# A change to a kernel

A Trainium2 kernel in Tile for eight cores. Each change is traced through the code before it is run; then its result is given, and at the end why.

## The inputs

From the reference program:

~~~python
kernel_name = 'mk_adaln_ffn_d1_seqx_r4_39654d'
~~~

The reference program's inputs, by name, type and shape, before any split over the cores:

~~~text
x: bfloat16 [64, 64, 1024]
cond_128: bfloat16 [64, 128]
fside_S_0: bfloat16 [64]
L0_cond_weight: bfloat16 [64, 16, 9]
L0_cond_c_weight: bfloat16 [64, 128]
L0_ffn_kernel: bfloat16 [1024, 1024]
L0_ffn_bias: bfloat16 [1024]
~~~

## The kernel

This version passes the check below.

~~~python
import concourse.bass as bass
from concourse import mybir
from concourse.libnrt import (
    PhysicalAddress,
    get_dma_mask_from_physical,
    logical_to_physical_core_id,
)
from concourse.masks import make_identity
F32 = mybir.dt.float32
BF16 = mybir.dt.bfloat16
F16 = mybir.dt.float16
I16 = mybir.dt.int16
ALU = mybir.AluOpType
ACTF = mybir.ActivationFunctionType
AX = mybir.AxisListType
ENG = mybir.EngineType
POOL, SP = ENG.Pool, ENG.SP
TINY = 1e-30
MAGIC = 1536.0
BIG = 12582912.0
ONES = 1.001937866210938
NT = 4
ARRIVE = [1, 2, 4, 6, 3, 5, 7]
W = 1032
def input_shard_spec():
    eight = ("core_a", "core_b", "hbm")
    return {
        "x": (eight, None, None),
        "cond_128": (eight, None),
        "L0_ffn_kernel": (None, eight),
    }
def kernel(tc, ins, outs):
    nc = tc.nc
    with (
        tc.sbuf_pool(name="const", bufs=1) as cp,
        tc.sbuf_pool(name="work", bufs=2) as wp,
        tc.psum_pool(name="ps", bufs=1) as pp,
    ):
        every = cp.tile([128, 8, 1024], BF16, name="every")
        recv = cp.tile([128, NT, 8, 1024], BF16, name="recv")
        with tc.collective(
            replica_groups=[list(range(8))],
            shared_outs=[every[:], recv[:]],
            sems=1 + NT * len(ARRIVE),
        ) as cc:
            with tc.manual_schedule(engines={ENG.PE, ENG.DVE, ENG.Activation, POOL, SP}):
                body(tc, nc, cc, cp, wp, pp, every, recv, ins, outs[0])
def body(tc, nc, cc, cp, wp, pp, every, recv, ins, out):
    x, cond, fside = ins["x"], ins["cond_128"], ins["fside_S_0"]
    w, cw = ins["L0_cond_weight"], ins["L0_cond_c_weight"]
    ker, fb = ins["L0_ffn_kernel"], ins["L0_ffn_bias"]
    PE, DVE, ACT, PL = nc.tensor, nc.vector, nc.scalar, nc.gpsimd
    def t_(shape, dt, name):
        return cp.tile(shape, dt, name=name)
    k8 = t_([128, 8, 128], BF16, "k8")
    kv = ker[:, :].rearrange("(p t) f -> p t f", t=8)
    fbr = t_([128, 8], BF16, "fbr")
    fbx = t_([33, 1024], BF16, "fbx")
    wn = t_([64, 144], BF16, "wn")
    cwn = t_([64, 128], BF16, "cwn")
    condn = t_([8, 128], BF16, "condn")
    fs = t_([1, 64], BF16, "fs")
    nc.sync.dma_start(out=k8[:], in_=kv)
    magic = t_([128, 1], F32, "magic")
    DVE.memset(magic[:], MAGIC)
    big = t_([33, 1], F32, "big")
    DVE.memset(big[:], BIG)
    warm = t_([128, 1], F32, "warm")
    ACT.activation(warm[:], magic[:], ACTF.Identity, bias=magic[:])
    ACT.dma_start(out=wn[:], in_=w[:, :, :].rearrange("o c k -> o (c k)"))
    ACT.dma_start(out=cwn[:], in_=cw[:, :])
    ACT.dma_start(out=condn[:], in_=cond[:, :])
    xd = [t_([98, 4, W], BF16, f"xd{i}") for i in range(NT)]
    xn = [t_([128, 1024], BF16, f"xn{i}") for i in range(NT)]
    def pads(i, eng):
        eng.memset(xd[i][0:96, :, 0:4], 0.0)
        eng.memset(xd[i][0:96, :, 1026:W], 0.0)
    def ones_rows(i, eng=None):
        (eng or PL).memset(xd[i][96:98, :, :].rearrange("p b l -> p (b l)").bitcast(F32), ONES)
    def load_x(i):
        src = x[2 * i : 2 * i + 2, :, :].rearrange("n (g c) l -> c (n g) l", c=32)
        for s in range(3):
            nc.sync.dma_start(out=xd[i][32 * s : 32 * s + 32, :, 4 - s : 1028 - s], in_=src)
    def load_xn(i):
        nc.sync.dma_start(out=xn[i][:], in_=x[2 * i : 2 * i + 2, :, :].rearrange("n c l -> (n c) l"))
    def half_tiles(name, shape, dt):
        return [pp.tile(shape, dt, name=f"{name}{h}", tag=f"half{h}", bufs=3) for h in range(2)]
    def flip_tiles(name, shape, dt):
        return [pp.tile(shape, dt, name=f"{name}{h}", tag=f"flip{h}") for h in range(2)]
    def keep_clock(tile, n):
        for _ in range(n):
            PE.matmul(tile[:], lhsT=zeros[:, 0:128], rhs=zeros[:], start=True, stop=True)
    pads(0, DVE)
    pads(1, DVE)
    load_x(0)
    ACT.dma_start(out=fs[:], in_=fside[:].unsqueeze(0))
    ACT.dma_start(out=fbr[:], in_=fb[:].rearrange("(p j) -> p j", j=8))
    ACT.dma_start(out=fbx[:], in_=fb[:].unsqueeze(0).broadcast_to([33, 1024]))
    load_x(1)
    zeros = t_([128, 512], BF16, "zeros")
    DVE.memset(zeros[:], 0.0)
    c0 = half_tiles("c", [128, 512], F32)
    keep_clock(c0[0], 4)
    identb = t_([128, 128], BF16, "identb")
    make_identity(nc, identb[:])
    mm = t_([128, 1], F32, "mm")
    PL.tensor_copy(mm[:], identb[:, 97:98])
    nm = t_([128, 1], F32, "nm")
    PL.tensor_scalar(nm[:], mm[:], -2.0, 1.0, op0=ALU.mult, op1=ALU.add)
    identh = t_([128, 128], F16, "identh")
    PL.tensor_copy(identh[:], identb[:])
    one2 = t_([1, 2], BF16, "one2")
    PL.memset(one2[:], 1.0)
    ones_rows(1, DVE)
    mask = t_([64, 2], F32, "mask")
    DVE.tensor_reduce(
        mask[:],
        identb[0:64, 0:64].rearrange("p (a g c) -> p g a c", a=2, g=2),
        axis=AX.XY,
        op=ALU.add,
    )
    wk = t_([64, 9, 2, 16], BF16, "wk")
    wv = wn[:].rearrange("o (c k) -> o k c", k=9)
    for g in range(2):
        PL.tensor_scalar(wk[:, :, g, :], wv, mask[:, g : g + 1], None, op0=ALU.mult)
    ones_rows(0)
    def half_max(am, h, half, axis):
        DVE.tensor_reduce(am[:, h : h + 1], half, axis=axis, op=ALU.max, apply_absolute_value=True)
    def scales(am, scale, inverse):
        DVE.tensor_scalar(am[:, 0:1], am[:, 0:1], TINY, 1.0 / 127.0, op0=ALU.max, op1=ALU.mult)
        DVE.tensor_scalar(scale[:], am[:, 1:2], 1.0 / 127.0, am[:, 0:1], op0=ALU.mult, op1=ALU.max)
        DVE.reciprocal(inverse[:], scale[:])
    kps = flip_tiles("kps", [128, 4, 128], BF16)
    for t in range(8):
        PE.transpose(kps[t // 4][:, t % 4, :], k8[:, t, :], identb[:])
    cps = pp.tile([128, 72], BF16, name="cps", tag="half1", bufs=3)
    PE.transpose(cps[:, 0:64], cwn[:], identb[0:64, 0:64])
    keep_clock(c0[0], 2)
    PE.transpose(cps[:, 64:72], condn[:], identb[0:8, 0:8])
    ksc = t_([128, 1], F32, "ksc")
    kin = t_([128, 1], F32, "kin")
    kam = t_([128, 2], F32, "kam")
    half_max(kam, 0, kps[0][:], AX.XY)
    half_max(kam, 1, kps[1][:], AX.XY)
    scales(kam, ksc, kin)
    k16 = [t_([128, 4, 128], F16, f"k16{h}") for h in range(2)]
    kq = [t_([128, 4, 128], BF16, f"kq{h}") for h in range(2)]
    mine = t_([128, 1024], BF16, "mine")
    cwt = t_([128, 64], BF16, "cwt")
    ct2 = t_([128, 8, 2], BF16, "ct2")
    fa = t_([128, 1], F32, "fa")
    fax = t_([128, 33], BF16, "fax")
    ACT.activation(k16[0][:], kps[0][:], ACTF.Identity, bias=magic[:], scale=kin[:])
    DVE.tensor_scalar(k16[1][:], kps[1][:], kin[:], MAGIC, op0=ALU.mult, op1=ALU.add)
    DVE.tensor_reduce(fa[:], fbr[:], axis=AX.X, op=ALU.max, apply_absolute_value=True)
    PL.tensor_copy(fax[:], fa[:].broadcast_to([128, 33]))
    DVE.tensor_scalar(kq[1][:], k16[1][:], -MAGIC, ksc[:], op0=ALU.add, op1=ALU.mult)
    DVE.tensor_scalar(kq[0][:], k16[0][:], -MAGIC, ksc[:], op0=ALU.add, op1=ALU.mult)
    ws01 = t_([96, 2, 64], BF16, "ws01")
    ws2 = t_([98, 8, 64], BF16, "ws2")
    ACT.copy(cwt[:], cps[:, 0:64])
    ACT.copy(ct2[:], cps[:, 64:72].unsqueeze(2).broadcast_to([128, 8, 2]))
    wps = pp.tile([128, 3, 64], BF16, name="wps", tag="half0", bufs=3)
    for j in range(3):
        PE.transpose(
            wps[0:96, j, :],
            wk[:, 3 * j : 3 * j + 3, :, :].rearrange("o k g c -> o (k g c)"),
            identb[0:64, 0:64],
        )
    ACT.copy(ws01[:], wps[0:96, 0:2, :])
    keep_clock(c0[0], 3)
    fps = pp.tile([33, 128], F32, name="fps", tag="flip1")
    PE.matmul(fps[:], lhsT=fax[:], rhs=identb[:], start=True, stop=True)
    kps2 = half_tiles("kps2", [128, 4, 128], BF16)
    for h in (1, 0):
        for t in range(4):
            PE.transpose(kps2[h][:, t, :], kq[h][:, t, :], identb[:])
    ACT.copy(mine[:, 512:1024], kps2[1][:].rearrange("p t f -> p (t f)"))
    DVE.tensor_copy(mine[:, 0:512], kps2[0][:].rearrange("p t f -> p (t f)"))
    inc = cc.remote_dma_broadcast_einops(every[:], mine[:], remote_sem=cc.sems[0], repeat="R p f -> S p R f")
    fam = t_([33, 1], F32, "fam")
    fsc = t_([33, 1], F32, "fsc")
    fin = t_([33, 1], F32, "fin")
    DVE.tensor_reduce(fam[:], fps[:], axis=AX.X, op=ALU.max)
    DVE.tensor_copy(ws2[0:96, 0:4, :], wps[0:96, 2:3, :].broadcast_to([96, 4, 64]))
    DVE.tensor_scalar(fsc[:], fam[:], TINY, 1.0 / 32767.0, op0=ALU.max, op1=ALU.mult)
    DVE.reciprocal(fin[:], fsc[:])
    bps = pp.tile([128, 8, 64], F32, name="bps", tag="flip0")
    PE.matmul(
        bps[96:98, :, :],
        lhsT=one2[:],
        rhs=fs[:].unsqueeze(1).broadcast_to([1, 8, 64]),
        start=True,
        stop=False,
    )
    for n in range(8):
        PE.matmul(bps[96:98, n, :], lhsT=ct2[:, n, :], rhs=cwt[:], start=False, stop=n == 7)
    bhi = t_([98, 8, 64], BF16, "bhi")
    def context_bias(a, b):
        r, n = slice(96, 98), slice(a, b)
        ACT.activation(bhi[r, n, :], bps[r, n, :], ACTF.Copy, scale=nm[r])
        DVE.scalar_tensor_tensor(ws2[r, n, :], bps[r, n, :], mm[r], bhi[r, n, :], op0=ALU.mult, op1=ALU.add)
    context_bias(0, 4)
    PL.tensor_copy(ws2[0:96, 4:8, :], ws2[0:96, 0:4, :])
    bq = t_([33, 1024], F32, "bq")
    bqx = t_([33, 1024], BF16, "bqx")
    ACT.activation(bq[:], fbx[:], ACTF.Identity, bias=big[:], scale=fin[:])
    pads(2, PL)
    pads(3, PL)
    PL.tensor_scalar(bq[:], bq[:], -BIG, fsc[:], op0=ALU.add, op1=ALU.mult)
    rows = [t_([128, 33], BF16, f"rows{i}") for i in range(NT)]
    for i in range(NT):
        PL.memset(rows[i][:], 0.0)
    cps_, xam, xsc, xinv, t16, xqT, il = {}, {}, {}, {}, {}, {}, {}
    def conv(i, c=None):
        c = c or half_tiles("c", [128, 512], F32)
        for h, j in ((0, 0), (0, 1), (1, 0), (1, 1), (0, 2), (1, 2)):
            s = 512 * h + 3 * j
            for b in range(2):
                for g in range(2):
                    p = 64 * b + 32 * g
                    gs = slice(32 * g, 32 * g + 32)
                    k = 96 if j < 2 else 98
                    PE.matmul(
                        c[h][p : p + 32, :],
                        lhsT=ws01[:, j, gs] if j < 2 else ws2[:, 2 * i + b, gs],
                        rhs=xd[i][0:k, 2 * b + g, s : s + 512],
                        start=j == 0,
                        stop=j == 2,
                    )
        cps_[i] = c
        xam[i] = t_([128, 2], F32, f"xam{i}")
        xsc[i] = t_([128, 1], F32, f"xsc{i}")
        xinv[i] = t_([128, 1], F32, f"xinv{i}")
    def conv_max(i, h):
        half_max(xam[i], h, cps_[i][h][:], AX.X)
    def conv_scales(i):
        scales(xam[i], xsc[i], xinv[i])
        b3 = rows[i]
        DVE.tensor_copy(b3[:, 0:33:32], xinv[i][:].broadcast_to([128, 2]))
        DVE.tensor_tensor(b3[:, 1:2], xinv[i][:], b3[:, 0:1], op=ALU.subtract)
        il[i] = b3
    def conv_quant(i):
        t = t_([128, 128, 8], F16, f"t16_{i}")
        for h in range(2):
            ACT.activation(
                t[:, 64 * h : 64 * h + 64, :].rearrange("r p t -> r (p t)"),
                cps_[i][h][:],
                ACTF.Identity,
                bias=magic[:],
                scale=xinv[i][:],
            )
        t16[i] = t
    tps = {}
    def flip(i):
        tps[i] = flip_tiles("xtp", [128, 5, 128], F16)
        xqT[i] = [t_([128, 4, 128], BF16, f"xqT{i}_{h}") for h in range(2)]
        for t in range(8):
            PE.transpose(tps[i][t // 4][:, t % 4, :], t16[i][:, :, t], identh[:])
        PE.transpose(tps[i][1][0:33, 4, :].bitcast(BF16), il[i][:], identb[:])
    def inv_rows(i, eng):
        row = t_([33, 128], BF16, f"il{i}")
        src = tps[i][1][0:33, 4, :].bitcast(BF16)
        if eng is ACT:
            ACT.copy(row[:], src)
        else:
            eng.tensor_copy(row[:], src)
        il[i] = row
    def unflip(i, h, eng):
        if eng is ACT:
            ACT.activation(xqT[i][h][:], tps[i][h][:, 0:4, :], ACTF.Copy, bias=-MAGIC)
        else:
            eng.tensor_scalar(xqT[i][h][:], tps[i][h][:, 0:4, :], -MAGIC, None, op0=ALU.add)
    yps, yam, ysc, yinv, osc, ob = {}, {}, {}, {}, {}, {}
    def y_tiles(i):
        yps[i] = half_tiles("y", [128, 512], F32)
        yam[i] = t_([128, 3], F32, f"yam{i}")
        yinv[i] = t_([128, 1], F32, f"yinv{i}")
        osc[i] = t_([128, 1], F32, f"osc{i}")
        ob[i] = t_([128, 1024], BF16, f"ob{i}")
    def ffn_bias(i, lo, n, start):
        h, o = lo // 512, lo % 512
        PE.matmul(yps[i][h][:, o : o + n], lhsT=il[i][:], rhs=bqx[:, lo : lo + n], start=start, stop=False)
    def ffn(i, lo, n, bias_first=False, between=None):
        h, o = lo // 512, lo % 512
        for t in range(8):
            if t == 4 and not bias_first:
                ffn_bias(i, lo, n, False)
            if t == 6 and between is not None:
                between()
            PE.matmul(
                yps[i][h][:, o : o + n],
                lhsT=xqT[i][t // 4][:, t % 4, :],
                rhs=every[:, lo // 128 : (lo + n) // 128, 128 * t : 128 * t + 128],
                start=t == 0 and not bias_first,
                stop=t == 7,
            )
    def y_max(i, k, lo, n):
        h, o = lo // 512, lo % 512
        am = yam[i][:, k : k + 1]
        DVE.tensor_reduce(am, yps[i][h][:, o : o + n], axis=AX.X, op=ALU.max, apply_absolute_value=True)
    def y_fold(i, k):
        am = yam[i]
        if k == 0:
            DVE.tensor_scalar(am[:, 0:1], am[:, 0:1], TINY, 1.0 / 127.0, op0=ALU.max, op1=ALU.mult)
        else:
            DVE.tensor_scalar(
                am[:, k : k + 1], am[:, k : k + 1], 1.0 / 127.0, am[:, k - 1 : k], op0=ALU.mult, op1=ALU.max
            )
    def y_scales(i, k):
        DVE.reciprocal(yinv[i][:], yam[i][:, k : k + 1])
        DVE.tensor_scalar(osc[i][:], yam[i][:, k : k + 1], xsc[i][:], None, op0=ALU.mult)
    yq = {}
    def y_quant(i, lo, n):
        h, o = lo // 512, lo % 512
        if (i, h) not in yq:
            yq[i, h] = wp.tile([128, 512], I16, name=f"yq{h}")
        ACT.activation(yq[i, h][:, o : o + n], yps[i][h][:, o : o + n], ACTF.Copy, scale=yinv[i][:])
    def finish(i, lo, n):
        h, o = lo // 512, lo % 512
        DVE.scalar_tensor_tensor(
            ob[i][:, lo : lo + n],
            yq[i, h][:, o : o + n],
            osc[i][:],
            xn[i][:, lo : lo + n],
            op0=ALU.mult,
            op1=ALU.add,
        )
    def ship(i, late=None):
        for arm in tc.SwitchCoreId([POOL, SP]):
            rank = arm.logical % 8
            def core(r):
                return logical_to_physical_core_id(arm.logical - rank + r, arm.node_id_4)
            def sem(r):
                return cc.sems[1 + len(ARRIVE) * i + ARRIVE.index(r)]
            if rank:
                to = core(0)
                pa = PhysicalAddress.from_phys(to)
                if late is not None and rank in (3, 5, 7):
                    PL.tensor_copy(gate[:], late)
                cc.remote_dma(
                    recv[:, i, rank, :],
                    ob[i][:],
                    remote_sem=sem(rank),
                    pid=pa.pnc,
                    routing_id=pa.rid,
                    dma_engine_mask=get_dma_mask_from_physical(arm.pa.phys, to),
                )
            else:
                def store(r, src):
                    n = 8 * r + 2 * i
                    nc.sync.dma_start(out=out[n : n + 2, :, :].rearrange("n c l -> (n c) l"), in_=src)
                store(0, ob[i][:])
                for r in ARRIVE:
                    n_inc = bin(get_dma_mask_from_physical(core(r), arm.pa.phys)).count("1")
                    cc.wait_inc(sem(r), n_inc, acquire=[recv[:, i, r, :]])
                    store(r, recv[:, i, r, :])
    gate = t_([128, 1], F32, "gate")
    conv(0, c0)
    conv_max(0, 0)
    conv_max(0, 1)
    conv_scales(0)
    context_bias(4, 8)
    conv_quant(0)
    PL.tensor_copy(bqx[:], bq[:])
    PL.tensor_tensor(bqx[32:33, :], bq[32:33, :], bqx[32:33, :], op=ALU.subtract)
    conv(1)
    y_tiles(0)
    keep_clock(yps[0][0], 4)
    conv_max(1, 0)
    conv_max(1, 1)
    conv_scales(1)
    flip(0)
    unflip(0, 0, DVE)
    unflip(0, 1, DVE)
    inv_rows(0, ACT)
    conv_quant(1)
    keep_clock(yps[0][0], 2)
    ffn_bias(0, 0, 512, True)
    ffn_bias(0, 512, 256, True)
    cc.wait_inc(cc.sems[0], inc, acquire=[every[:]])
    load_x(2)
    load_xn(0)
    load_x(3)
    load_xn(1)
    load_xn(2)
    load_xn(3)
    ones_rows(2)
    ones_rows(3)
    ffn(0, 0, 512, bias_first=True)
    ffn(0, 512, 256, bias_first=True)
    ffn(0, 768, 256)
    flip(1)
    conv(2)
    y_max(0, 0, 0, 512)
    y_fold(0, 0)
    y_max(0, 1, 512, 256)
    y_fold(0, 1)
    y_max(0, 2, 768, 256)
    y_fold(0, 2)
    y_scales(0, 2)
    unflip(1, 0, ACT)
    unflip(1, 1, DVE)
    for lo, n in ((0, 256), (256, 256), (512, 512)):
        y_quant(0, lo, n)
        finish(0, lo, n)
    inv_rows(1, ACT)
    conv_max(2, 0)
    conv_max(2, 1)
    conv_scales(2)
    ship(0, xam[2][:, 0:1])
    conv_quant(2)
    y_tiles(1)
    ffn(1, 0, 512)
    ffn(1, 512, 512)
    flip(2)
    conv(3)
    y_max(1, 0, 0, 512)
    y_fold(1, 0)
    y_max(1, 1, 512, 512)
    y_fold(1, 1)
    y_scales(1, 1)
    unflip(2, 0, ACT)
    unflip(2, 1, DVE)
    for lo in (0, 512):
        y_quant(1, lo, 512)
        finish(1, lo, 512)
    inv_rows(2, ACT)
    ship(1)
    conv_max(3, 0)
    conv_max(3, 1)
    conv_scales(3)
    conv_quant(3)
    y_tiles(2)
    ffn(2, 0, 512)
    ffn(2, 512, 512, between=lambda: flip(3))
    y_max(2, 0, 0, 512)
    y_fold(2, 0)
    unflip(3, 0, ACT)
    unflip(3, 1, DVE)
    inv_rows(3, ACT)
    y_max(2, 1, 512, 512)
    y_fold(2, 1)
    y_scales(2, 1)
    for lo in (0, 512):
        y_quant(2, lo, 512)
        finish(2, lo, 512)
    ship(2)
    y_tiles(3)
    ffn(3, 0, 512)
    ffn(3, 512, 512)
    y_max(3, 0, 0, 512)
    y_fold(3, 0)
    y_max(3, 1, 512, 512)
    y_fold(3, 1)
    y_scales(3, 1)
    for lo in (0, 512):
        y_quant(3, lo, 512)
        finish(3, lo, 512)
    ship(3)
~~~

## The check

Each version is built for the chip and then run in the instruction-level simulator with its race detector on. The run must end, and the outputs must be finite and agree with the reference within bounds. A version can fail by a data race, a semaphore race, a deadlock, NaN or inf, wrong values, a read of memory that it has not written, or a refusal by the build. The simulator fills memory that was never written with NaN and refuses most reads of bytes that still belong to an earlier tile. Tile gives a tile its slot at its first write; tiles of one tag take their slots in the order in which the code first writes them, while other ready work may be reordered; a deadlock over slots is found when the kernel is built.

## Change 1, to the kernel above

~~~diff
--- before.py
+++ after.py
@@ -37,11 +37,11 @@
         tc.psum_pool(name="ps", bufs=1) as pp,
     ):
         every = cp.tile([128, 8, 1024], BF16, name="every")
-        recv = cp.tile([128, NT, 8, 1024], BF16, name="recv")
+        recv = cp.tile([128, 2 * NT, 8, 512], BF16, name="recv")
         with tc.collective(
             replica_groups=[list(range(8))],
             shared_outs=[every[:], recv[:]],
-            sems=1 + NT * len(ARRIVE),
+            sems=1 + 2 * NT * len(ARRIVE),
         ) as cc:
             with tc.manual_schedule(engines={ENG.PE, ENG.DVE, ENG.Activation, POOL, SP}):
                 body(tc, nc, cc, cp, wp, pp, every, recv, ins, outs[0])
@@ -71,7 +71,7 @@
     ACT.dma_start(out=cwn[:], in_=cw[:, :])
     ACT.dma_start(out=condn[:], in_=cond[:, :])
     xd = [t_([98, 4, W], BF16, f"xd{i}") for i in range(NT)]
-    xn = [t_([128, 1024], BF16, f"xn{i}") for i in range(NT)]
+    xn = [t_([128, 2, 512], BF16, f"xn{i}") for i in range(NT)]
     def pads(i, eng):
         eng.memset(xd[i][0:96, :, 0:4], 0.0)
         eng.memset(xd[i][0:96, :, 1026:W], 0.0)
@@ -82,7 +82,11 @@
         for s in range(3):
             nc.sync.dma_start(out=xd[i][32 * s : 32 * s + 32, :, 4 - s : 1028 - s], in_=src)
     def load_xn(i):
-        nc.sync.dma_start(out=xn[i][:], in_=x[2 * i : 2 * i + 2, :, :].rearrange("n c l -> (n c) l"))
+        for h in range(2):
+            nc.sync.dma_start(
+                out=xn[i][64 * h : 64 * h + 64, :, :],
+                in_=x[2 * i : 2 * i + 2, :, 512 * h : 512 * h + 512].rearrange("n c l -> c n l"),
+            )
     def half_tiles(name, shape, dt):
         return [pp.tile(shape, dt, name=f"{name}{h}", tag=f"half{h}", bufs=3) for h in range(2)]
     def flip_tiles(name, shape, dt):
@@ -169,12 +173,12 @@
         )
     ACT.copy(ws01[:], wps[0:96, 0:2, :])
     keep_clock(c0[0], 3)
-    fps = pp.tile([33, 128], F32, name="fps", tag="flip1")
-    PE.matmul(fps[:], lhsT=fax[:], rhs=identb[:], start=True, stop=True)
     kps2 = half_tiles("kps2", [128, 4, 128], BF16)
     for h in (1, 0):
         for t in range(4):
             PE.transpose(kps2[h][:, t, :], kq[h][:, t, :], identb[:])
+    fps = pp.tile([33, 128], F32, name="fps", tag="flip1")
+    PE.matmul(fps[:], lhsT=fax[:], rhs=identb[:], start=True, stop=True)
     ACT.copy(mine[:, 512:1024], kps2[1][:].rearrange("p t f -> p (t f)"))
     DVE.tensor_copy(mine[:, 0:512], kps2[0][:].rearrange("p t f -> p (t f)"))
     inc = cc.remote_dma_broadcast_einops(every[:], mine[:], remote_sem=cc.sems[0], repeat="R p f -> S p R f")
@@ -203,15 +207,16 @@
     context_bias(0, 4)
     PL.tensor_copy(ws2[0:96, 4:8, :], ws2[0:96, 0:4, :])
     bq = t_([33, 1024], F32, "bq")
-    bqx = t_([33, 1024], BF16, "bqx")
+    bqx = t_([128, 1024], BF16, "bqx")
+    PL.memset(bqx[32:128, :], 0.0)
     ACT.activation(bq[:], fbx[:], ACTF.Identity, bias=big[:], scale=fin[:])
     pads(2, PL)
     pads(3, PL)
     PL.tensor_scalar(bq[:], bq[:], -BIG, fsc[:], op0=ALU.add, op1=ALU.mult)
-    rows = [t_([128, 33], BF16, f"rows{i}") for i in range(NT)]
+    rows = [t_([128, 128], BF16, f"rows{i}") for i in range(NT)]
     for i in range(NT):
         PL.memset(rows[i][:], 0.0)
-    cps_, xam, xsc, xinv, t16, xqT, il = {}, {}, {}, {}, {}, {}, {}
+    cps_, xam, xsc, xinv, xs, t16, xqT, il = {}, {}, {}, {}, {}, {}, {}, {}
     def conv(i, c=None):
         c = c or half_tiles("c", [128, 512], F32)
         for h, j in ((0, 0), (0, 1), (1, 0), (1, 1), (0, 2), (1, 2)):
@@ -239,108 +244,103 @@
         b3 = rows[i]
         DVE.tensor_copy(b3[:, 0:33:32], xinv[i][:].broadcast_to([128, 2]))
         DVE.tensor_tensor(b3[:, 1:2], xinv[i][:], b3[:, 0:1], op=ALU.subtract)
-        il[i] = b3
-    def conv_quant(i):
-        t = t_([128, 128, 8], F16, f"t16_{i}")
-        for h in range(2):
-            ACT.activation(
-                t[:, 64 * h : 64 * h + 64, :].rearrange("r p t -> r (p t)"),
-                cps_[i][h][:],
-                ACTF.Identity,
-                bias=magic[:],
-                scale=xinv[i][:],
-            )
-        t16[i] = t
+        xs[i] = t_([128, 2], F32, f"xs{i}")
+        for b in range(2):
+            for h in range(2):
+                PL.tensor_copy(xs[i][64 * h : 64 * h + 64, b : b + 1], xsc[i][64 * b : 64 * b + 64, :])
+    def conv_quant(i, h):
+        if h == 0:
+            t16[i] = t_([128, 128, 8], F16, f"t16_{i}")
+        ACT.activation(
+            t16[i][:, 64 * h : 64 * h + 64, :].rearrange("r p t -> r (p t)"),
+            cps_[i][h][:],
+            ACTF.Identity,
+            bias=magic[:],
+            scale=xinv[i][:],
+        )
     tps = {}
+    def inv_rows(i):
+        ps = pp.tile([128, 128], BF16, name="ilp", tag="flip1")
+        PE.transpose(ps[:], rows[i][:], identb[:])
+        il[i] = t_([128, 128], BF16, f"il{i}")
+        ACT.copy(il[i][:], ps[:])
     def flip(i):
-        tps[i] = flip_tiles("xtp", [128, 5, 128], F16)
+        tps[i] = flip_tiles("xtp", [128, 4, 128], F16)
         xqT[i] = [t_([128, 4, 128], BF16, f"xqT{i}_{h}") for h in range(2)]
         for t in range(8):
             PE.transpose(tps[i][t // 4][:, t % 4, :], t16[i][:, :, t], identh[:])
-        PE.transpose(tps[i][1][0:33, 4, :].bitcast(BF16), il[i][:], identb[:])
-    def inv_rows(i, eng):
-        row = t_([33, 128], BF16, f"il{i}")
-        src = tps[i][1][0:33, 4, :].bitcast(BF16)
-        if eng is ACT:
-            ACT.copy(row[:], src)
-        else:
-            eng.tensor_copy(row[:], src)
-        il[i] = row
     def unflip(i, h, eng):
         if eng is ACT:
             ACT.activation(xqT[i][h][:], tps[i][h][:, 0:4, :], ACTF.Copy, bias=-MAGIC)
         else:
             eng.tensor_scalar(xqT[i][h][:], tps[i][h][:, 0:4, :], -MAGIC, None, op0=ALU.add)
-    yps, yam, ysc, yinv, osc, ob = {}, {}, {}, {}, {}, {}
-    def y_tiles(i):
-        yps[i] = half_tiles("y", [128, 512], F32)
-        yam[i] = t_([128, 3], F32, f"yam{i}")
-        yinv[i] = t_([128, 1], F32, f"yinv{i}")
-        osc[i] = t_([128, 1], F32, f"osc{i}")
-        ob[i] = t_([128, 1024], BF16, f"ob{i}")
-    def ffn_bias(i, lo, n, start):
-        h, o = lo // 512, lo % 512
-        PE.matmul(yps[i][h][:, o : o + n], lhsT=il[i][:], rhs=bqx[:, lo : lo + n], start=start, stop=False)
-    def ffn(i, lo, n, bias_first=False, between=None):
-        h, o = lo // 512, lo % 512
+    yps, ysc, yinv, osc, yq, ob = {}, {}, {}, {}, {}, {}
+    def y_tile(u):
+        yps[u] = pp.tile([128, 512], F32, name="y", tag=f"half{u % 2}", bufs=3)
+    def ffn_bias(u, start):
+        i, b = divmod(u, 2)
+        for h in range(2):
+            PE.matmul(
+                yps[u][64 * h : 64 * h + 64, :],
+                lhsT=il[i][:, 64 * b : 64 * b + 64],
+                rhs=bqx[:, 512 * h : 512 * h + 512],
+                start=start,
+                stop=False,
+            )
+    def ffn(u, bias_first=False, between=None):
+        i, b = divmod(u, 2)
         for t in range(8):
             if t == 4 and not bias_first:
-                ffn_bias(i, lo, n, False)
+                ffn_bias(u, False)
             if t == 6 and between is not None:
                 between()
-            PE.matmul(
-                yps[i][h][:, o : o + n],
-                lhsT=xqT[i][t // 4][:, t % 4, :],
-                rhs=every[:, lo // 128 : (lo + n) // 128, 128 * t : 128 * t + 128],
-                start=t == 0 and not bias_first,
-                stop=t == 7,
+            for h in range(2):
+                PE.matmul(
+                    yps[u][64 * h : 64 * h + 64, :],
+                    lhsT=xqT[i][t // 4][:, t % 4, 64 * b : 64 * b + 64],
+                    rhs=every[:, 4 * h : 4 * h + 4, 128 * t : 128 * t + 128],
+                    start=t == 0 and not bias_first,
+                    stop=t == 7,
+                )
+    def y_max(u):
+        i, b = divmod(u, 2)
+        am = t_([128, 2], F32, f"yam{u}")
+        ysc[u] = t_([128, 1], F32, f"ysc{u}")
+        yinv[u] = t_([128, 1], F32, f"yinv{u}")
+        osc[u] = t_([128, 1], F32, f"osc{u}")
+        DVE.tensor_reduce(am[:, 0:1], yps[u][:], axis=AX.X, op=ALU.max, apply_absolute_value=True)
+        for h in range(2):
+            DVE.tensor_scalar(
+                am[64 * h : 64 * h + 64, 1:2],
+                am[64 - 64 * h : 128 - 64 * h, 0:1],
+                TINY,
+                1.0 / 127.0,
+                op0=ALU.max,
+                op1=ALU.mult,
             )
-    def y_max(i, k, lo, n):
-        h, o = lo // 512, lo % 512
-        am = yam[i][:, k : k + 1]
-        DVE.tensor_reduce(am, yps[i][h][:, o : o + n], axis=AX.X, op=ALU.max, apply_absolute_value=True)
-    def y_fold(i, k):
-        am = yam[i]
-        if k == 0:
-            DVE.tensor_scalar(am[:, 0:1], am[:, 0:1], TINY, 1.0 / 127.0, op0=ALU.max, op1=ALU.mult)
-        else:
-            DVE.tensor_scalar(
-                am[:, k : k + 1], am[:, k : k + 1], 1.0 / 127.0, am[:, k - 1 : k], op0=ALU.mult, op1=ALU.max
-            )
-    def y_scales(i, k):
-        DVE.reciprocal(yinv[i][:], yam[i][:, k : k + 1])
-        DVE.tensor_scalar(osc[i][:], yam[i][:, k : k + 1], xsc[i][:], None, op0=ALU.mult)
-    yq = {}
-    def y_quant(i, lo, n):
-        h, o = lo // 512, lo % 512
-        if (i, h) not in yq:
-            yq[i, h] = wp.tile([128, 512], I16, name=f"yq{h}")
-        ACT.activation(yq[i, h][:, o : o + n], yps[i][h][:, o : o + n], ACTF.Copy, scale=yinv[i][:])
-    def finish(i, lo, n):
-        h, o = lo // 512, lo % 512
-        DVE.scalar_tensor_tensor(
-            ob[i][:, lo : lo + n],
-            yq[i, h][:, o : o + n],
-            osc[i][:],
-            xn[i][:, lo : lo + n],
-            op0=ALU.mult,
-            op1=ALU.add,
-        )
-    def ship(i, late=None):
+        DVE.tensor_scalar(ysc[u][:], am[:, 0:1], 1.0 / 127.0, am[:, 1:2], op0=ALU.mult, op1=ALU.max)
+        DVE.reciprocal(yinv[u][:], ysc[u][:])
+        DVE.tensor_scalar(osc[u][:], ysc[u][:], xs[i][:, b : b + 1], None, op0=ALU.mult)
+    def y_quant(u):
+        yq[u] = wp.tile([128, 512], I16, name="yq")
+        ACT.activation(yq[u][:], yps[u][:], ACTF.Copy, scale=yinv[u][:])
+    def finish(u):
+        i, b = divmod(u, 2)
+        ob[u] = t_([128, 512], BF16, f"ob{u}")
+        DVE.scalar_tensor_tensor(ob[u][:], yq[u][:], osc[u][:], xn[i][:, b, :], op0=ALU.mult, op1=ALU.add)
+    def ship(u):
         for arm in tc.SwitchCoreId([POOL, SP]):
             rank = arm.logical % 8
             def core(r):
                 return logical_to_physical_core_id(arm.logical - rank + r, arm.node_id_4)
             def sem(r):
-                return cc.sems[1 + len(ARRIVE) * i + ARRIVE.index(r)]
+                return cc.sems[1 + len(ARRIVE) * u + ARRIVE.index(r)]
             if rank:
                 to = core(0)
                 pa = PhysicalAddress.from_phys(to)
-                if late is not None and rank in (3, 5, 7):
-                    PL.tensor_copy(gate[:], late)
                 cc.remote_dma(
-                    recv[:, i, rank, :],
-                    ob[i][:],
+                    recv[:, u, rank, :],
+                    ob[u][:],
                     remote_sem=sem(rank),
                     pid=pa.pnc,
                     routing_id=pa.rid,
@@ -348,36 +348,39 @@
                 )
             else:
                 def store(r, src):
-                    n = 8 * r + 2 * i
-                    nc.sync.dma_start(out=out[n : n + 2, :, :].rearrange("n c l -> (n c) l"), in_=src)
-                store(0, ob[i][:])
+                    nc.sync.dma_start(
+                        out=out[8 * r + u, :, :].rearrange("c (h l) -> h c l", h=2),
+                        in_=src,
+                    )
+                store(0, ob[u][:])
                 for r in ARRIVE:
                     n_inc = bin(get_dma_mask_from_physical(core(r), arm.pa.phys)).count("1")
-                    cc.wait_inc(sem(r), n_inc, acquire=[recv[:, i, r, :]])
-                    store(r, recv[:, i, r, :])
-    gate = t_([128, 1], F32, "gate")
+                    cc.wait_inc(sem(r), n_inc, acquire=[recv[:, u, r, :]])
+                    store(r, recv[:, u, r, :])
     conv(0, c0)
     conv_max(0, 0)
     conv_max(0, 1)
     conv_scales(0)
     context_bias(4, 8)
-    conv_quant(0)
-    PL.tensor_copy(bqx[:], bq[:])
+    conv_quant(0, 0)
+    PL.tensor_copy(bqx[0:33, :], bq[:])
     PL.tensor_tensor(bqx[32:33, :], bq[32:33, :], bqx[32:33, :], op=ALU.subtract)
     conv(1)
-    y_tiles(0)
-    keep_clock(yps[0][0], 4)
+    y_tile(0)
+    keep_clock(yps[0], 4)
+    inv_rows(0)
+    conv_quant(0, 1)
     conv_max(1, 0)
     conv_max(1, 1)
-    conv_scales(1)
     flip(0)
     unflip(0, 0, DVE)
     unflip(0, 1, DVE)
-    inv_rows(0, ACT)
-    conv_quant(1)
-    keep_clock(yps[0][0], 2)
-    ffn_bias(0, 0, 512, True)
-    ffn_bias(0, 512, 256, True)
+    conv_scales(1)
+    conv_quant(1, 0)
+    conv_quant(1, 1)
+    keep_clock(yps[0], 3)
+    ffn_bias(0, True)
+    y_tile(1)
     cc.wait_inc(cc.sems[0], inc, acquire=[every[:]])
     load_x(2)
     load_xn(0)
@@ -387,74 +390,69 @@
     load_xn(3)
     ones_rows(2)
     ones_rows(3)
-    ffn(0, 0, 512, bias_first=True)
-    ffn(0, 512, 256, bias_first=True)
-    ffn(0, 768, 256)
+    ffn(0, bias_first=True)
+    ffn(1)
+    inv_rows(1)
     flip(1)
     conv(2)
-    y_max(0, 0, 0, 512)
-    y_fold(0, 0)
-    y_max(0, 1, 512, 256)
-    y_fold(0, 1)
-    y_max(0, 2, 768, 256)
-    y_fold(0, 2)
-    y_scales(0, 2)
+    y_max(0)
+    y_quant(0)
+    finish(0)
+    ship(0)
+    y_max(1)
     unflip(1, 0, ACT)
-    unflip(1, 1, DVE)
-    for lo, n in ((0, 256), (256, 256), (512, 512)):
-        y_quant(0, lo, n)
-        finish(0, lo, n)
-    inv_rows(1, ACT)
+    unflip(1, 1, ACT)
+    y_quant(1)
     conv_max(2, 0)
+    finish(1)
+    ship(1)
     conv_max(2, 1)
     conv_scales(2)
-    ship(0, xam[2][:, 0:1])
-    conv_quant(2)
-    y_tiles(1)
-    ffn(1, 0, 512)
-    ffn(1, 512, 512)
+    conv_quant(2, 0)
+    conv_quant(2, 1)
+    y_tile(2)
+    ffn(2)
+    y_tile(3)
+    ffn(3)
+    y_max(2)
+    y_quant(2)
+    finish(2)
+    ship(2)
+    inv_rows(2)
     flip(2)
     conv(3)
-    y_max(1, 0, 0, 512)
-    y_fold(1, 0)
-    y_max(1, 1, 512, 512)
-    y_fold(1, 1)
-    y_scales(1, 1)
+    y_max(3)
     unflip(2, 0, ACT)
+    y_quant(3)
     unflip(2, 1, DVE)
-    for lo in (0, 512):
-        y_quant(1, lo, 512)
-        finish(1, lo, 512)
-    inv_rows(2, ACT)
-    ship(1)
     conv_max(3, 0)
+    finish(3)
+    ship(3)
     conv_max(3, 1)
     conv_scales(3)
-    conv_quant(3)
-    y_tiles(2)
-    ffn(2, 0, 512)
-    ffn(2, 512, 512, between=lambda: flip(3))
-    y_max(2, 0, 0, 512)
-    y_fold(2, 0)
+    conv_quant(3, 0)
+    conv_quant(3, 1)
+    y_tile(4)
+    ffn(4)
+    y_max(4)
+    y_quant(4)
+    finish(4)
+    ship(4)
+    def flip_last():
+        inv_rows(3)
+        flip(3)
+    y_tile(5)
+    ffn(5, between=flip_last)
     unflip(3, 0, ACT)
     unflip(3, 1, DVE)
-    inv_rows(3, ACT)
-    y_max(2, 1, 512, 512)
-    y_fold(2, 1)
-    y_scales(2, 1)
-    for lo in (0, 512):
-        y_quant(2, lo, 512)
-        finish(2, lo, 512)
-    ship(2)
-    y_tiles(3)
-    ffn(3, 0, 512)
-    ffn(3, 512, 512)
-    y_max(3, 0, 0, 512)
-    y_fold(3, 0)
-    y_max(3, 1, 512, 512)
-    y_fold(3, 1)
-    y_scales(3, 1)
-    for lo in (0, 512):
-        y_quant(3, lo, 512)
-        finish(3, lo, 512)
-    ship(3)
+    y_max(5)
+    y_quant(5)
+    finish(5)
+    ship(5)
+    for u in (6, 7):
+        y_tile(u)
+        ffn(u)
+        y_max(u)
+        y_quant(u)
+        finish(u)
+        ship(u)
~~~

### Trace

1. Hunks in order.
 - `recv` becomes `[128, 8, 8, 512]` and the collective takes 57 semaphores instead of 29.
 - `xn[i]` becomes `[128, 2, 512]`, loaded by two DMAs of 64 partitions.
 - `fps` (tag `flip1`) moves after the `kps2` transposes.
 - `bqx` grows to 128 partitions with `PL.memset(bqx[32:128, :], 0.0)`; `rows` grows to `[128, 128]`.
 - `conv_scales` gains `xs[i]`, filled by Pool copies across partition halves; `conv_quant` is split by half.
 - `inv_rows` gets its own PSUM tile `ilp` on `flip1`.
 - The ffn works in units u = 2i+b. Partitions 64h..64h+63 of one bank hold columns 512h..512h+511 of sample u.
 - `ship(u)` sends 512 columns, and its stores use a new DRAM pattern; the `gate` is removed. The tail is reordered.

2. Space. `recv` was 4·8·1024·2 = 65536 bytes per partition and is now 8·8·512·2 = 65536. `ob` is 8·1024 = 8192 bytes, as before. `rows` adds 4·190 = 760 bytes. PSUM is 3+3 `half` banks plus 2 `flip` banks, 8 in all. The semaphore index tops out at 1+7·7+6 = 56 of 57. Nothing overruns.

3. Do the ffn operands line up? For u=1 (i=0, b=1), h=1, `lhsT=xqT[0][t // 4][:, t % 4, 64:128]` is [128,64], `rhs=every[:, 4:8, 128t:128t+128]` is 512 columns, and the output is `yps[1][64:128, :]`. Row 64b+c of the conv becomes channel c of sample b. For u=7 the indices are i=3, b=1. The shapes agree.

4. Do the two `start=True` groups in one bank clear each other? h=0 writes quadrants 0 and 1, h=1 writes quadrants 2 and 3. The Trainium skill's PSUM page makes the cleared region the bank times the written quadrants, so the groups are independent. `keep_clock(yps[0], 3)` covers the whole bank, but `ffn_bias(0, True)` restarts both halves afterwards. Closed.

5. Bias over K=128. `rows[i]` is zeroed in full, then columns 0, 1 and 32 are written. `il[i]` is a full 128×128 transpose, so its rows 33..127 are zero. `bqx` rows 33..127 come from the memset, rows 0..31 from `PL.tensor_copy(bqx[0:33, :], bq[:])`, and row 32 from that copy and the `PL.tensor_tensor` subtract after it. No NaN meets a zero, and the value is the old one.

6. Scales. `am[64h.., 1]` takes the other half's maximum times 1/127, and `ysc` is the larger of the two, so both halves of a row share one scale. `xs[64h+c, b] = xsc[64b+c]` matches `osc`. `xn[64h+c, b, l]` is `x[2i+b, c, 512h+l]`, which matches `ob`. The values hold.

7. Slots of `half1`, in first-write order: c0[1], cps, kps2[1], c1[1], y1, c2[1], y3, c3[1], y5, y7. c0[1] now lives until `conv_quant(0, 1)`, which sits on ACT behind the `il0` copy, which waits for a PE transpose behind `conv(1)`. Is that a cycle? Only if c1[1] had to take c0[1]'s slot. By then cps (read by `cwt` and `ct2`) and kps2[1] (read into `mine`) are released, and slots come from the free pool. No cycle follows. For `half0`, y0 follows c1[0], and `conv_quant(0, 0)` precedes the copy.

8. Slots of `flip1`: kps1, fps, ilp0, xtp1(0), ilp1, xtp1(1), ilp2, xtp1(2), ilp3, xtp1(3). fps is read by `fam`. ilp1 needs `unflip(0, 1, DVE)`, which stands earlier. ilp2 needs `unflip(1, 1, ACT)`, before `y_quant(1)`. ilp3, inside `ffn(5)` at t=6, needs `unflip(2, 1, DVE)`; its ACT copy stands behind `y_quant(4)`, which needs only `ffn(4)`, already issued on PE. No loop appears.

9. `ship`. For u=0 rank 3 uses semaphore 1+4 = 5, for u=7 it uses 54; each (u, rank) has its own. `recv[:, u, r, :]` is sent once and acquired before its store. Dropping `gate` removes a delay in ranks 3, 5 and 7 only; arrivals remain ordered by `cc.wait_inc(sem(r), n_inc, ...)`.

10. Shape of the store. `out[8 * r + u, :, :].rearrange("c (h l) -> h c l", h=2)` is [2,64,512], while `src` is [128,512]. The element order agrees (partition 64h+c). Every other printed DMA gives both sides the same shape. The Trainium skill lets k be taken from each side's slowest dimension separately, so differing dimensions are meaningful (k = 2 here). Whether the builder requires equal shapes is not shown.

11. Partition ranges of new operands. The Pool copies and the DVE halves start at 0 or 64 with 64 partitions. `PL.memset(bqx[32:128, :], 0.0)` covers 96 partitions from start 32. Every printed compute access that starts at 32, 64 or 96 otherwise stays within 32 partitions from 32 or 96, or 64 from 64: `c[h][p : p + 32, :]`, `bps[96:98]`, `bqx[32:33, :]`. Only this memset runs from quadrant 1 through quadrant 3. The Trainium skill does not say whether a span of 96 from start 32 is legal, so this is a doubt the printed lines do not close.

12. Weighing. Values, slots, semaphores and PSUM bits hold on the traced schedules. Two build-time doubts remain: the 96-partition memset from partition 32, the only access of that form, and the store whose sides differ in shape. Both would be met at the build, before any run. The forecast is a refusal by the build, most likely at the memset, with a pass as the close alternative.

Verdict before the run: the build refuses it (chance of passing: 42 in 100).

### Result

The version was refused by the build.

~~~text
AssertionError: Memset output 0 (bqx_263) accesses 96 partitions starting at partition 32; an SBUF/PSUM operand of a non-DMA instruction must start at partition 0 (up to 128 partitions), 64 (up to 64) or 32 or 96 (up to 32)
~~~

## Trying a fix

Step 11 named this fault. The message's 96 partitions from partition 32 are the new `PL.memset(bqx[32:128, :], 0.0)`; for an operand of a non-DMA instruction a start at 32 allows up to 32. A repair can zero rows 33 to 127 through a legal span, and `bqx[:]` does so from partition 0.

~~~diff
--- before.py
+++ after.py
@@ -209,5 +209,5 @@
     bq = t_([33, 1024], F32, "bq")
     bqx = t_([128, 1024], BF16, "bqx")
-    PL.memset(bqx[32:128, :], 0.0)
+    PL.memset(bqx[:], 0.0)
     ACT.activation(bq[:], fbx[:], ACTF.Identity, bias=big[:], scale=fin[:])
     pads(2, PL)
~~~

A start at partition 0 allows all 128 partitions. Rows 0 to 32 are zeroed too, but `PL.tensor_copy(bqx[0:33, :], bq[:])` stands later on the same engine and overwrites them before any matmul reads them; no space is added. Other new compute operands start at 0 with up to 128 partitions or at 64 with 64. The store with sides [2,64,512] and [128,512] remains the main doubt, since the first refusal may have hidden it. A pass is the likelier end. Chance of passing: 72 in 100.

The patched version passed the check.

The run confirms that the full-height memset is accepted, and that the store of a [2,64,512] side against a [128,512] side builds and gives values within bounds. It was a simulator run, and the patched version was not run on a chip. The patch cures the fault for the check and undoes no part of the change. It adds only a write of zeros to rows 0 to 31, which `PL.tensor_copy(bqx[0:33, :], bq[:])` overwrites anyway.

## Why change 1 failed

The rule that decides the case comes from the builder's message: for an SBUF/PSUM operand of a non-DMA instruction, a start at 32 allows at most 32 partitions, whatever the size of the tile. The new rows of `bqx` still need to be written, because the bias matmul now reads all 128 of its rows, and such a read of memory that the kernel has not written fails the check. Before the change `bqx` had 33 partitions, the bias matmul contracted over just those, and no memset was needed.

On a chip. The build refuses this version, so no program exists and nothing reaches a chip.

The trace in hindsight. The forecast was right. Step 11 decided it: it counted the span and set it against the other compute accesses. It could not state the limit, which the message supplies, so that step rested partly on a guess about the builder.

Step 10 says "Every other printed DMA gives both sides the same shape". The broadcast `cc.remote_dma_broadcast_einops(every[:], mine[:], ...)` has `[128, 8, 1024]` against `[128, 1024]`.

Step 10's doubt about the store is settled: the patched version has it and passes. That pass also bears out the conclusion of steps 7 and 8, that no cycle over slots arises, in the build and simulator.

Step 7's order is wrong at its head. Before `conv(0, c0)` only `c0[0]` is written, by `keep_clock`, so `c0[1]` is first written after cps and kps2[1]: the order on `half1` is cps, kps2[1], c0[1], c1[1]. The conclusion stands, because cps and kps2[1] are released without waiting for `conv_quant(0, 1)`.

Step 8 says that `y_quant(4)` "needs only `ffn(4)`". It also reads `yinv[4]`, which `y_max(4)` writes on the Vector engine, and its `yq` tile, with two slots, needs `finish(2)`; both stand earlier in the code, so no loop follows.

To carry over. When a change adds a non-DMA instruction with an SBUF or PSUM operand that starts at a partition other than 0, count its partitions against the builder's limits: up to 64 from 64, up to 32 from 32 or 96. Check this especially where a tile is widened and its new rows are zeroed in one memset.
